# A change to a kernel

A Trainium2 kernel in raw Bass. Each change is traced through the code before it is run; then its result is given, and at the end why.

## The kernel

This version passes the check below. Parts that the changes do not touch are left out, as marked.

~~~python
import concourse.bass as bass
from concourse import mybir
from contextlib import ExitStack
def gated_cross_attention_moe_kernel(nc, x, ctx_tokens, g_xattn, g_ffn, Wq, Wk, Wv, Wo, bo,
                                     gate_w, w1, b1, w2, b2, out):
    f32 = mybir.dt.float32
    f32r = mybir.dt.float32r
    u32 = mybir.dt.uint32
    i32 = mybir.dt.int32
    ALU = mybir.AluOpType
    ACT = mybir.ActivationFunctionType
    AX = mybir.AxisListType.X
    ds = bass.ds
    P = 128
    B, S, D = x.shape
# ... lines 16 to 19 left out
    E, _, F = w1.shape
    TOP = 2
    NT = B * S // P
    TB = S // P
    KD = D // P
    NP = HD // P
    NF = F // P
    HM = H * M
    CH = 512
    NCH = S // CH
    BANK = 512
    NQ = B * TOP
    SCALE = DH ** -0.5
    EPS = 1e-5
    LEAD, LAG = 2, 3
# ... lines 35 to 45 left out
    xt = place("xt", [P, NT, D])
# ... lines 47 to 50 left out
    stats1 = place("stats1", [P, NT, 6])
    stats2 = stats1
    mean1 = place("mean1", [P, NT])
    rstd1 = place("rstd1", [P, NT])
    mean2 = place("mean2", [P, NT])
    rstd2 = place("rstd2", [P, NT])
    ve = place("ve", [P, TB])
    dm = place("dm", [P, TB])
    nu = place("nu", [P, TB])
    half_bits = place("half_bits", [P, TB], i32)
# ... lines 61 to 75 left out
    swt = place("swt", [P, NQ])
# ... lines 77 to 90 left out
    stage_w1 = [place("stage_w1_0", [P, KD, F], at=first2)]
    stage_w2 = [place("stage_w2_0", [P, NF, D], at=first2)]
    w1_hi = [place("w1_hi_0", [P, KD, F], f32r, at=first2)]
    w1_lo = [place("w1_lo_0", [P, KD, F], f32r, at=first2)]
    w2_hi = [place("w2_hi_0", [P, NF, D], f32r, at=first2)]
    w2_lo = [place("w2_lo_0", [P, NF, D], f32r, at=first2)]
# ... lines 97 to 100 left out
    yb = place("yb", [P, 2, D], at=first3)
# ... lines 102 to 116 left out
    w1_hi.append(place("w1_hi_1", [P, KD, F], f32r, at=second2))
    w1_lo.append(place("w1_lo_1", [P, KD, F], f32r, at=second2))
    w2_hi.append(place("w2_hi_1", [P, NF, D], f32r, at=second2))
    w2_lo.append(place("w2_lo_1", [P, NF, D], f32r, at=second2))
# ... lines 121 to 124 left out
    def as_f32(ap):
        return ap.bitcast(f32)
    stack = ExitStack()
    with stack:
        ps = stack.enter_context(nc.psum_tensor("ps", [P, 8, BANK], f32))
        def sem(name):
            return stack.enter_context(nc.semaphore(name))
        ld_ctx, ld_wk, ld_wq, ld_wv, ld_wo = (sem("ld_" + n) for n in ("ctx", "wk", "wq", "wv", "wo"))
        ld_x = [sem(f"ld_x_{b}") for b in range(B)]
        ld_small, ld_b12 = sem("ld_small"), sem("ld_b12")
        ident_ready, zeros_ready, rows_ready = sem("ident_ready"), sem("zeros_ready"), sem("rows_ready")
        tanh_done, tgbo_ready = sem("tanh_done"), sem("tgbo_ready")
        grp_done, grp_act, grp_dve = sem("grp_done"), sem("grp_act"), sem("grp_dve")
        grp_hi = sem("grp_hi")
        stats_done, ln_step = sem("stats_done"), sem("ln_step")
        ln_ready, xc_ready = sem("ln_ready"), sem("xc_ready")
        xn_ready, xT_done, xhi_ready, xlo_ready = (
            sem(n) for n in ("xn_ready", "xT_done", "xhi_ready", "xlo_ready"))
        scores_done, head_done, max_done, sub_done, exp_done, sum_done, recip_done, mul_done = (
            sem(n) for n in ("scores_done", "head_done", "max_done", "sub_done", "exp_done", "sum_done",
                             "recip_done", "mul_done"))
        pT_done, phi_ready, plo_ready, out_done, x1a_done, x1_done = (
            sem(n) for n in ("pT_done", "phi_ready", "plo_ready", "out_done", "x1a_done", "x1_done"))
        y_ready, yT_done, yhi_ready, ylo_ready = (
            sem(n) for n in ("y_ready", "yT_done", "yhi_ready", "ylo_ready"))
# ... lines 150 to 160 stand in the diff
                  + [("A", i) for i in range(8)] + [("vT", i) for i in range(2)]
                  + [("VW", i) for i in range(8)])
        number = {g: n for n, g in enumerate(groups)}
        EARLY = number[("vT", 0)]
        GRP_BANK = {g: n % 8 if n < EARLY else 4 + (n - EARLY) % 3 for n, g in enumerate(groups)}
# ... lines 166 to 173 left out
        def wait_group_read(eng, kind, i):
            who, n = reader[(kind, i)]
            eng.wait_ge(grp_act if who == "act" else grp_dve, n)
        LOGITS = [0, 6]
        STEPS = list(range(-LEAD, NT + LAG))
        Y_FROM = TB + LAG + 1
# ... lines 180 to 186 stand in the diff
                if s < LOOP0:
                    step(s, s % 2)
            with eng.Fori(0, (LOOP1 - LOOP0) // 2) as i:
                step(LOOP0 + i * 2, 0)
                step(LOOP0 + 1 + i * 2, 1)
            for s in STEPS:
                if s >= LOOP1:
                    if s == Y_FROM:
# ... lines 195 to 200 stand in the diff
        def active(t):
            return not isinstance(t, int) or 0 <= t < NT
        def wait_pos(eng, s, v):
            if not isinstance(v, int) or v > 0:
                eng.wait_ge(s, v)
        block = stack.enter_context(nc.Block())
        @block.sync
        def _(sp):
            def load_x(b):
                sp.dma_start(xt[:, b * TB:(b + 1) * TB, :],
                             xf[b * S:(b + 1) * S, :].rearrange("(t p) d -> p t d", p=P)).then_inc(ld_x[b], 16)
            sp.dma_start(ctx_sb[:, :], ctx_tokens.rearrange("b m d -> (b m) d")).then_inc(ld_ctx, 16)
            sp.dma_start(wk_sb[:, :, :], Wk.rearrange("(k p) n -> p k n", p=P)).then_inc(ld_wk, 16)
            sp.dma_start(wq_sb[:, :, :], Wq.rearrange("(k p) n -> p k n", p=P)).then_inc(ld_wq, 16)
            load_x(0)
            sp.dma_start(wv_sb[:, :, :], Wv.rearrange("(k p) n -> p k n", p=P)).then_inc(ld_wv, 16)
            sp.dma_start(wo_sb[:, :, :], Wo.rearrange("(k p) n -> p k n", p=P)).then_inc(ld_wo, 16)
            load_x(1)
            sp.wait_ge(grp_done, len(groups))
            sp.dma_start(b1_sb[:, :], b1).then_inc(ld_b12, 16)
            sp.dma_start(b2_sb[:, :], b2).then_inc(ld_b12, 16)
            for q in range(NQ):
                b, slot = q // TOP, q % TOP
# ... lines 224 to 236 stand in the diff
                             xt[:, ds(i * 2, 2), :]).then_inc(stored, 16)
            sp.wait_ge(stored, 16 * (NT // 2))
        @block.gpsimd
        def _(pool):
            nc.gpsimd.memset(ident[:, :], 0.0).then_inc(zeros_ready, 1)
# ... lines 242 to 247 left out
            for e in range(E):
                last = nc.gpsimd.memset(iota_row[:, e:e + 1], float(e))
            last.then_inc(rows_ready, 1)
            def step(s, par):
                t = s - 1
                if active(t):
# ... lines 254 to 256 left out
                    nc.gpsimd.tensor_tensor(pr, pr, rs[:, q, :].unsqueeze(2).broadcast_to([P, H, M]),
                                            ALU.mult).then_inc(mul_done, 1)
                t = s + LEAD
                if active(t):
                    wait_pos(pool, xT_done, t - 1)
                    tile = xt[:, ds(t, 1), :].rearrange("p o d -> p (o d)")
                    nc.gpsimd.tensor_tensor(xn[:, par, :], tile, mean1[:, ds(t, 1)].broadcast_to([P, D]),
                                            ALU.subtract).then_inc(xc_ready, 1)
                    pool.wait_ge(xc_ready, t + 1)
                    nc.gpsimd.tensor_tensor(xn[:, par, :], xn[:, par, :], rstd1[:, ds(t, 1)].broadcast_to([P, D]),
# ... lines 267 to 272 stand in the diff
            act.dma_start(gg[:, 1:2], g_ffn.rearrange("(o n) -> o n", o=1).broadcast_to([P, 1])).then_inc(ld_small, 16)
            act.dma_start(bo_row[:, :], bo.rearrange("(o n) -> o n", o=1)).then_inc(ld_small, 16)
            act.dma_start(gate_sb[:, :, :], gate_w.rearrange("(k p) e -> p k e", p=P)).then_inc(ld_small, 16)
            def y_high(t, bank, c0, until):
                act.wait_ge(yT_done, until)
                for k in range(KD):
                    last = nc.scalar.activation(yT_hi[:, k, t * P:(t + 1) * P],
                                                ps[:, bank, c0 + k * P:c0 + (k + 1) * P],
                                                ACT.Copy, accum_out=ysum[:, k, t:t + 1])
                last.then_inc(yhi_ready, 1)
            def route(b):
                act.wait_ge(route_sub, b + 1)
                nc.scalar.activation(row[:, 2, :], row[:, 1, :], ACT.Exp).then_inc(route_exp, 1)
            def group(kind, i):
                n = number[(kind, i)]
                bank = ps[:, GRP_BANK[(kind, i)], :]
                if kind in ("kT", "vT") and i % 2 == 0:
# ... lines 290 to 292 left out
                    for h in range(2):
                        r = slice(h * DH, (h + 1) * DH)
                        last = nc.scalar.activation(
                            dst[r, 4 * i:4 * i + 4, :, h * M:(h + 1) * M],
                            bank[r, :].rearrange("p (m b j) -> p m b j", m=4, b=B), ACT.Copy,
                            scale=SCALE if kind == "kT" else 1.0)
                    last.then_inc(grp_act, 1)
                if kind == "wqT" and i % 2 == 0:
                    act.wait_ge(grp_done, n + 1)
                    nc.scalar.activation(wqT[:, 2 * i:2 * i + 2, :],
                                         bank.rearrange("p (m c) -> p m c", m=2), ACT.Copy).then_inc(grp_act, 1)
                if kind == "A":
# ... lines 305 to 307 left out
                    nc.scalar.activation(dst, bank.rearrange("p (m b x) -> p m b x", m=2, b=B),
                                         ACT.Copy).then_inc(grp_hi, 1)
                if kind == "VW":
                    act.wait_ge(grp_done, n + 1)
                    nc.scalar.activation(vw[:, 2 * i:2 * i + 2, 0:D], bank.rearrange("p (m n) -> p m n", m=2),
                                         ACT.Copy, scale=tg[:, 0:1]).then_inc(grp_hi, 1)
# ... lines 314 to 317 left out
            def value_groups():
# ... lines 319 to 321 left out
            def step(s, par):
                t = s - 2
                if active(t):
                    for half in range(2):
                        act.wait_ge(pT_done, 2 * t + half + 1)
                        if half == 0:
                            wait_pos(act, out_done, t - 1)
                        nc.scalar.activation(pT_hi[:, par, 4 * half:4 * half + 4, :],
                                             ps[:, 4 + half, :].rearrange("p (m i) -> p m i", m=4),
                                             ACT.Copy).then_inc(phi_ready, 1)
                for y in norm_tiles(s):
                    y_high(y, 7, y % 2 * D, norm_tiles(s)[-1] + 1)
# ... lines 334 to 339 left out
                if active(t):
# ... lines 341 to 343 left out
                    nc.scalar.activation(xT_hi[:, q, :, :], ps[:, 7, 0:D].rearrange("p (k i) -> p k i", k=KD),
                                         ACT.Copy).then_inc(xhi_ready, 1)
                t = s
                if active(t):
                    act.wait_ge(max_done, t + 1)
                    wait_pos(act, pT_done, 2 * (t - 1))
                    for h in range(H // 2, H):
                        c0 = h * M
                        last = nc.scalar.activation(sx[:, par, c0:c0 + M], ps[:, 2 * par + 1, c0 - BANK:c0 - BANK + M],
                                                    ACT.Exp, bias=mx[:, par, h:h + 1],
# ... lines 354 to 367 stand in the diff
                    if b > 0:
                        act.wait_ge(oTT_done, (b - 1) * (TB // 2) + (c + 1) * (TB // 2 // NCH))
                    for d in range(KD):
                        nc.scalar.activation(oT[:, d, c * CH:(c + 1) * CH], ps[:, 2 * c + d, :], ACT.Identity,
                                             bias=b2sel[:, b, d:d + 1]).then_inc(oT_ready, 1)
            act.sem_inc(gelu_done, FREE_BANKS)
            for q in range(NQ):
                b, slot = q // TOP, q % TOP
                if slot == 0 and b > 0:
# ... lines 377 to 383 stand in the diff
                        act.wait_ge(hlo_ready, n + 1)
                        nc.scalar.activation(gel[:, f % 2, :], ps[:, 4 + f % 2, :], ACT.Gelu,
                                             bias=b1sel[:, b, f, slot:slot + 1]).then_inc(gelu_done, 1)
                        if q + 1 < NQ:
# ... lines 388 to 399 stand in the diff
            ln = [0]
            def link(ins):
# ... lines 402 to 435 stand in the diff
                if kind == "ctxT":
                    dve.wait_ge(grp_done, n + 1)
                    nc.vector.tensor_copy(ctxT[:, :, :], bank[:, 0:D].rearrange("p (k i) -> p k i", k=KD)).then_inc(grp_dve, 1)
                if kind in ("kT", "vT") and i % 2 == 1:
# ... lines 440 to 442 left out
                    for h in range(2):
                        r = slice(h * DH, (h + 1) * DH)
                        last = nc.vector.tensor_scalar(
                            dst[r, 4 * i:4 * i + 4, :, h * M:(h + 1) * M],
                            bank[r, :].rearrange("p (m b j) -> p m b j", m=4, b=B),
                            SCALE if kind == "kT" else 1.0, None, ALU.mult)
# ... lines 449 to 453 left out
                if kind == "A" and i == 3:
                    x_stats(0)
                if kind == "A":
# ... lines 457 to 460 left out
                    nc.vector.tensor_tensor(view[1], bank.rearrange("p (m b x) -> p m b x", m=2, b=B),
                                            as_f32(view[0]), ALU.subtract).then_inc(grp_dve, 1)
                if kind == "VW":
                    dve.wait_ge(grp_hi, 8 + i + 1)
                    nc.vector.scalar_tensor_tensor(vw[:, 2 * i:2 * i + 2, D:2 * D],
                                                   bank.rearrange("p (m n) -> p m n", m=2), tg[:, 0:1],
                                                   as_f32(vw[:, 2 * i:2 * i + 2, 0:D]), ALU.mult,
                                                   ALU.subtract).then_inc(grp_dve, 1)
            for g in groups[:EARLY]:
                group(*g)
            def value_groups():
                dve.wait_ge(tanh_done, 1)
                nc.vector.tensor_scalar(bo_parts[:, 0:D], bo_row[:, :], tg[0:1, 0:1], None, ALU.mult).then_inc(tgbo_ready, 1)
                dve.wait_ge(tgbo_ready, 1)
                nc.vector.scalar_tensor_tensor(bo_parts[:, D:2 * D], bo_row[:, :], tg[0:1, 0:1],
# ... lines 476 to 482 stand in the diff
                t = s - LAG
                if active(t):
                    tile = xt[:, ds(t, 1), :].rearrange("p o d -> p (o d)")
                    dve.wait_ge(out_done, t + 1)
                    nc.vector.tensor_tensor(tile, ps[:, 6, D:2 * D], tile, ALU.add).then_inc(x1a_done, 1)
                    dve.wait_ge(x1a_done, t + 1)
                    nc.vector.tensor_tensor(tile, ps[:, 6, 0:D], tile, ALU.add).then_inc(x1_done, 1)
                    dve.wait_ge(x1_done, t + 1)
                    nc.vector.bn_stats(stats2[:, ds(t, 1), :].rearrange("p o s -> p (o s)"), tile).then_inc(stats_done, 1)
                t = s - 2
                if active(t):
                    for half in range(2):
                        dve.wait_ge(phi_ready, 2 * t + half + 1)
                        nc.vector.tensor_tensor(pT_lo[:, par, 4 * half:4 * half + 4, :],
                                                ps[:, 4 + half, :].rearrange("p (m i) -> p m i", m=4),
                                                as_f32(pT_hi[:, par, 4 * half:4 * half + 4, :]),
                                                ALU.subtract).then_inc(plo_ready, 1)
                t = s - 1
                if active(t):
                    q = (par - 1) % 2
                    dve.wait_ge(exp_done, t + 1)
                    nc.vector.tensor_reduce(sm[:, q, 0:H // 2], sx[:, q, 0:BANK].rearrange("p (h m) -> p h m", m=M),
                                            AX, ALU.add).then_inc(sum_done, 1)
# ... lines 506 to 509 left out
                for y in norm_tiles(s):
                    y_low(y, 7, y % 2 * D, norm_tiles(s)[-1] + 1)
# ... lines 512 to 517 left out
                if active(t):
                    q = (par + 1) % 2
                    dve.wait_ge(xhi_ready, t + 1)
                    nc.vector.tensor_tensor(xT_lo[:, q, :, :], ps[:, 7, 0:D].rearrange("p (k i) -> p k i", k=KD),
                                            as_f32(xT_hi[:, q, :, :]), ALU.subtract).then_inc(xlo_ready, 1)
                t = s
                if active(t):
                    dve.wait_ge(max_done, t + 1)
                    wait_pos(dve, pT_done, 2 * (t - 1))
                    nc.vector.tensor_tensor(sx[:, par, 0:BANK].rearrange("p (h m) -> p h m", m=M),
                                            sc[:, 0:H // 2, :],
# ... lines 529 to 534 stand in the diff
                wait_pos(dve, yT_done, done)
                nc.vector.tensor_scalar(yb[:, t % 2, :], xt[:, t, :], mean2[:, t:t + 1], rstd2[:, t:t + 1],
                                        ALU.subtract, ALU.mult).then_inc(y_ready, 1)
            def y_low(t, bank, c0, until):
                dve.wait_ge(yhi_ready, until)
                nc.vector.tensor_tensor(yT_lo[:, :, t * P:(t + 1) * P],
                                        ps[:, bank, c0:c0 + D].rearrange("p (k i) -> p k i", k=KD),
                                        as_f32(yT_hi[:, :, t * P:(t + 1) * P]), ALU.subtract).then_inc(ylo_ready, 1)
            def norm_begins():
                dve.wait_ge(stats_done, NT + TB)
# ... lines 545 to 564 stand in the diff
                link(nc.vector.reciprocal(row[:, 8, 0:1], row[:, 7, 0:1]))
                link(nc.vector.tensor_scalar(row[:, 9, 0:TOP], row[:, 4, 0:TOP], row[:, 8, 0:1], None, ALU.mult))
                link(nc.vector.tensor_scalar(row[:, 13, 0:TOP], row[:, 9, 0:TOP], tg[0:1, 1:2], None, ALU.mult))
                for slot in range(TOP):
                    last = nc.vector.tensor_scalar(hot[:, slot, :], iota_row[:, :], row[:, 6, slot:slot + 1],
                                                   None, ALU.is_equal)
                link(last)
                link(nc.vector.tensor_scalar(hot[:, TOP, :], hot[:, 0, :], row[:, 13, 0:1], None, ALU.mult))
                nc.vector.scalar_tensor_tensor(hot[:, TOP, :], hot[:, 1, :], row[:, 13, 1:2], hot[:, TOP, :],
                                               ALU.mult, ALU.add).then_inc(hot_ready, 1)
# ... lines 575 to 603 stand in the diff
                nc.vector.tensor_tensor(tiles, ps[:, 6 + pair % 2, :].rearrange("p (t d) -> p t d", t=2), tiles,
                                        ALU.add).then_inc(x2_done, 1)
# ... lines 606 to 612 stand in the diff
                        dve.wait_ge(w2_done, n + 1)
                        nc.vector.tensor_copy(h_hi[:, f % 4, :], gel[:, f % 2, :]).then_inc(hhi_ready, 1)
                        dve.wait_ge(hhi_ready, n + 1)
                        nc.vector.tensor_tensor(h_lo[:, f % 4, :], gel[:, f % 2, :], as_f32(h_hi[:, f % 4, :]),
# ... lines 617 to 634 stand in the diff
            for pair in range(2, NT // 2):
                second_residual(pair)
        @block.tensor
        def _(pe):
            mm = nc.tensor.matmul
# ... lines 640 to 687 left out
            def value_groups():
                for g in groups[EARLY:]:
                    group(*g)
            def step(s, par):
                t = s - 2
                if active(t):
                    pe.wait_ge(mul_done, t + 1)
                    for half in range(2):
                        wait_pos(pe, plo_ready, 2 * t + half - 1)
# ... lines 697 to 701 left out
                for y in norm_tiles(s):
                    pe.wait_ge(xlo_ready, min(s + 1, NT))
                    y_transpose(y, 7, y % 2 * D)
                t = s
                if active(t):
                    pe.wait_ge(xlo_ready, t + 1)
# ... lines 708 to 717 left out
                if active(t):
                    q = (par + 1) % 2
                    pe.wait_ge(xn_ready, t + 1)
                    wait_pos(pe, xlo_ready, t)
                    if len(norm_tiles(s)):
                        pe.wait_ge(ylo_ready, norm_tiles(s)[-1] + 1)
# ... lines 724 to 727 left out
                if active(t):
                    wait_pos(pe, x1_done, t)
# ... lines 730 to 733 left out
                    for m in range(NP):
                        if m % 4 == 0:
                            pe.wait_ge(plo_ready, 2 * t + m // 4 + 1)
                        mm(ps[:, 6, :], pT_hi[:, par, m, :], vw[:, ds(bm + m, 1), :].rearrange("p o n -> p (o n)"),
                           start=False, stop=False)
                        last = mm(ps[:, 6, 0:D], pT_lo[:, par, m, :],
                                  vw[:, ds(bm + m, 1), 0:D].rearrange("p o n -> p (o n)"),
                                  start=False, stop=(m == NP - 1))
                    last.then_inc(out_done, 1)
            def y_transpose(t, bank, c0):
                pe.wait_ge(y_ready, t + 1)
                for k in range(KD):
                    last = nc.tensor.transpose(ps[:, bank, c0 + k * P:c0 + (k + 1) * P],
                                               yb[:, t % 2, k * P:(k + 1) * P], ident[:, :])
                last.then_inc(yT_done, 1)
            def route(b):
                pe.wait_ge(rep_ready, b + 1)
                for k in range(KD):
                    last = mm(ps[0:1, LOGITS[b], 0:E], rep[:, k, b:b + 1], gate_sb[:, k, :],
                              start=(k == 0), stop=(k == KD - 1))
                last.then_inc(logits_done, 1)
            def route_select(b):
                pe.wait_ge(hot_ready, b + 1)
                for r in range(TOP + 1):
                    last = mm(ps[0:E, LOGITS[b], 16 + r:17 + r], hot[:, r, :], ones_row[0:1, 0:1],
                              start=True, stop=True)
                last.then_inc(hotT_done, 1)
                pe.wait_ge(hotT_ready, b + 1)
                pe.wait_ge(ld_b12, 32)
                sel = ps[:, LOGITS[b] + 1, :]
                for f in range(NF):
                    mm(sel[:, f * TOP:(f + 1) * TOP], b1_sb[:, f * P:(f + 1) * P], hotT[:, 0:TOP], start=True, stop=True)
                for k in range(KD):
                    mm(sel[:, 32 + k:33 + k], b2_sb[:, k * P:(k + 1) * P], hotT[:, TOP:TOP + 1], start=True, stop=True)
                mm(sel[:, 64:64 + TOP], ones_row[:, :], row[:, 13, 0:TOP], start=True, stop=True).then_inc(sel_done, 1)
            def route_first():
                pe.wait_ge(sub_done, NT - 1)
# ... lines 771 to 789 stand in the diff
                slot, n = q % TOP, (c + q * NCH) * NF + f
                tok = (c + q // TOP * NCH) * CH
                pe.wait_ge(gelu_done, n + 1)
                for k in range(KD):
                    hi, lo = (w[slot][:, k, f * P:(f + 1) * P] for w in (w1_hi, w1_lo))
                    last = three(ps[:, 4 + f % 2, :], hi, lo, yT_hi[:, k, ds(tok, CH)], yT_lo[:, k, ds(tok, CH)],
                                 k == 0, k == KD - 1)
                last.then_inc(h_done, 1)
            def second_layer(q, c, f):
                slot, n = q % TOP, (c + q * NCH) * NF + f
                if f == 0 and q >= TOP:
                    pe.wait_ge(oT_ready, q // TOP * NCH * KD)
                pe.wait_ge(hlo_ready, n + 1 + FREE_GELS)
                for d in range(KD):
                    hi, lo = (w[slot][:, f, d * P:(d + 1) * P] for w in (w2_hi, w2_lo))
                    acc = ps[:, ds(c * KD + d, 1), :].rearrange("p o n -> p (o n)")
                    last = three(acc, hi, lo, h_hi[:, f % 4, :], h_lo[:, f % 4, :],
                                 slot == 0 and f == 0, slot == TOP - 1 and f == NF - 1)
                last.then_inc(w2_done, 1)
            def back(pair):
                c = pair // (CH // P // 2)
                pe.wait_ge(oT_ready, (c + 1) * KD)
                if pair >= 2:
                    pe.wait_ge(x2_done, pair - 1)
                for j in range(2 * KD):
                    t0 = (2 * pair + j // KD) * P % S
# ... lines 816 to 831 stand in the diff
                    back(0)
                    back(1)
            for pair in range(2, NT // 2):
                back(pair)
# ... lines 836 to 854 left out
~~~

## The check

Each version is built for the chip and then run in the instruction-level simulator with its race detector on. The run must end, and the outputs must be finite and agree with the reference within bounds. A version can fail by a data race, a semaphore race, a deadlock, NaN or inf, wrong values, a read of memory that it has not written, or a refusal by the build. The simulator fills memory that was never written with NaN and refuses most reads of bytes that still belong to an earlier tile.

## Change 1, to the kernel above

~~~diff
--- before.py
+++ after.py
@@ -150,11 +150,24 @@
         rep_ready, logits_done, route_step, route_sub, route_exp, idx_ready, hot_ready, hotT_done, hotT_ready, sel_done, sel_ready = (
             sem(n) for n in ("rep_ready", "logits_done", "route_step", "route_sub", "route_exp", "idx_ready", "hot_ready",
                              "hotT_done", "hotT_ready", "sel_done", "sel_ready"))
-        staged = [sem("staged_0"), sem("staged_1")]
+        staged_w1 = [sem("staged_w1_0"), sem("staged_w1_1")]
+        staged_w2 = [sem("staged_w2_0"), sem("staged_w2_1")]
         w_hi_done, w_lo_done = sem("w_hi_done"), sem("w_lo_done")
         h_done, gelu_done, hhi_ready, hlo_ready, w2_done = (
             sem(n) for n in ("h_done", "gelu_done", "hhi_ready", "hlo_ready", "w2_done"))
         FREE_BANKS, FREE_GELS, FREE_SPLITS = 2, 2, 4
+        PIECES0 = 4
+        Y1_FROM = 5
+        MEANS_AT, LOGITS_AT, PROBS_AT, SELECT_AT = 9, 10, 11, 12
+        def y1_tiles(n):
+            return range(TB + 2 * (n - Y1_FROM), TB + 2 * (n - Y1_FROM) + 2) if Y1_FROM <= n < Y1_FROM + TB // 2 else ()
+        def over_chunks(eng, q, body):
+            if q == 0:
+                for c in range(NCH):
+                    body(c)
+            else:
+                with eng.Fori(0, NCH) as c:
+                    body(c)
         oT_ready, oTT_done, x2_done, stored = (
             sem(n) for n in ("oT_ready", "oTT_done", "x2_done", "stored"))
         groups = ([("ctxT", 0)] + [("kT", i) for i in range(2)] + [("wqT", i) for i in range(4)]
@@ -180,7 +193,8 @@
         ROUTE_AT = Y_FROM + TB // 2
         LOOP0, LOOP1 = LAG + 1, Y_FROM
         assert (LOOP1 - LOOP0) % 2 == 0 and ROUTE_AT == NT
-        def run_steps(eng, step, value_groups=lambda: None, norm_begins=lambda: None, route=lambda: None):
+        def run_steps(eng, step, value_groups=lambda: None, norm_begins=lambda: None, route=lambda: None,
+                      before_last=lambda s: None):
             for s in STEPS:
                 if s == 1:
                     value_groups()
@@ -195,6 +209,8 @@
                         norm_begins()
                     if s == ROUTE_AT:
                         route()
+                    if s > ROUTE_AT:
+                        before_last(s)
                     step(s, s % 2)
         def norm_tiles(s):
             return range(2 * (s - Y_FROM), 2 * (s - Y_FROM) + 2) if isinstance(s, int) and Y_FROM <= s < ROUTE_AT else ()
@@ -224,13 +240,13 @@
                 if q < TOP:
                     sp.wait_ge(*((x1_done, 1) if slot == 0 else (out_done, NT)))
                 else:
-                    sp.wait_ge(w_lo_done, 2 + 2 * NCH * NF * (q - TOP))
+                    sp.wait_ge(w_lo_done, PIECES0 + 2 * NCH * NF * (q - TOP))
                 sp.wait_ge(idx_ready, b + 1)
                 e = sp.value_load(idx[0:1, b, slot:slot + 1], min_val=0, max_val=E - 1)
                 sp.dma_start(stage_w1[slot][:, :, :],
-                             w1[ds(e, 1), :, :].rearrange("o (k p) n -> p (o k) n", p=P)).then_inc(staged[slot], 16)
+                             w1[ds(e, 1), :, :].rearrange("o (k p) n -> p (o k) n", p=P)).then_inc(staged_w1[slot], 16)
                 sp.dma_start(stage_w2[slot][:, :, :],
-                             w2[ds(e, 1), :, :].rearrange("o (k p) n -> p (o k) n", p=P)).then_inc(staged[slot], 16)
+                             w2[ds(e, 1), :, :].rearrange("o (k p) n -> p (o k) n", p=P)).then_inc(staged_w2[slot], 16)
             with sp.Fori(0, NT // 2) as i:
                 sp.wait_ge(x2_done, i + 1)
                 sp.dma_start(out[ds(i * 2 * P, 2 * P), :].rearrange("(t p) d -> p t d", p=P),
@@ -267,6 +283,14 @@
                                             ALU.mult).then_inc(xn_ready, 1)
             pool.wait_ge(ln_ready, 1)
             run_steps(pool, step)
+            pool.wait_ge(ln_ready, 3)
+            for t in range(TB, NT):
+                pool.wait_ge(yT_done, t - 1)
+                nc.gpsimd.tensor_tensor(yb[:, t % 2, :], xt[:, t, :], mean2[:, t:t + 1].broadcast_to([P, D]),
+                                        ALU.subtract).then_inc(xc_ready, 1)
+                pool.wait_ge(xc_ready, NT + t - TB + 1)
+                nc.gpsimd.tensor_tensor(yb[:, t % 2, :], yb[:, t % 2, :], rstd2[:, t:t + 1].broadcast_to([P, D]),
+                                        ALU.mult).then_inc(y_ready, 1)
         @block.scalar
         def _(act):
             act.dma_start(gg[:, 0:1], g_xattn.rearrange("(o n) -> o n", o=1).broadcast_to([P, 1])).then_inc(ld_small, 16)
@@ -354,14 +378,16 @@
                                                     accum_out=sm[:, par, h:h + 1])
                     last.then_inc(head_done, 1)
             run_steps(act, step, value_groups, route=lambda: route(0))
-            act.wait_ge(staged[0], 32)
+            act.wait_ge(staged_w1[0], 16)
+            for half in range(2):
+                cols = slice(half * F // 2, (half + 1) * F // 2)
+                nc.scalar.activation(w1_hi[0][:, :, cols], stage_w1[0][:, :, cols], ACT.Copy).then_inc(w_hi_done, 1)
+            act.wait_ge(staged_w2[0], 16)
             act.wait_ge(sel_ready, 1)
-            nc.scalar.activation(w1_hi[0][:, :, :], stage_w1[0][:, :, :], ACT.Copy).then_inc(w_hi_done, 1)
-            nc.scalar.activation(w2_hi[0][:, :, :], stage_w2[0][:, :, :], ACT.Copy,
-                                 scale=swt[:, 0:1]).then_inc(w_hi_done, 1)
-            for t in range(TB, NT):
-                y_high(t, 6 + t % 2, 0, t + 1)
-            route(1)
+            for half in range(2):
+                rows = slice(half * NF // 2, (half + 1) * NF // 2)
+                nc.scalar.activation(w2_hi[0][:, rows, :], stage_w2[0][:, rows, :], ACT.Copy,
+                                     scale=swt[:, 0:1]).then_inc(w_hi_done, 1)
             def finish(b, chunks):
                 act.wait_ge(w2_done, (b + 1) * TOP * NCH * NF + FREE_SPLITS)
                 for c in chunks:
@@ -377,7 +403,7 @@
                     finish(b - 1, range(NCH))
                 if slot == TOP - 1 and b + 1 < B:
                     act.wait_ge(sel_ready, b + 2)
-                with act.Fori(0, NCH) as c:
+                def chunk(c):
                     for f in range(NF):
                         n = (c + q * NCH) * NF + f
                         act.wait_ge(h_done, n + 1)
@@ -388,12 +414,19 @@
                             nxt = 1 - slot
                             if f == 0:
                                 act.wait_ge(w2_done, q * NCH * NF + FREE_SPLITS)
-                                act.wait_ge(staged[nxt], ((q + 1) // TOP + 1) * 32)
+                                act.wait_ge(staged_w1[nxt], ((q + 1) // TOP + 1) * 16)
+                                act.wait_ge(staged_w2[nxt], ((q + 1) // TOP + 1) * 16)
                             nc.scalar.activation(w1_hi[nxt][:, ds(c, 1), f * P:(f + 1) * P],
                                                  stage_w1[nxt][:, ds(c, 1), f * P:(f + 1) * P],
                                                  ACT.Copy).then_inc(w_hi_done, 1)
                             nc.scalar.activation(w2_hi[nxt][:, f, ds(c * P, P)], stage_w2[nxt][:, f, ds(c * P, P)],
                                                  ACT.Copy, scale=swt[:, q + 1:q + 2]).then_inc(w_hi_done, 1)
+                        if q == 0:
+                            for t in y1_tiles(n):
+                                y_high(t, 6 + t % 2, 0, t + 1)
+                            if n == PROBS_AT:
+                                route(1)
+                over_chunks(act, q, chunk)
             finish(B - 1, range(NCH))
         @block.vector
         def _(dve):
@@ -402,34 +435,38 @@
                 ln[0] += 1
                 ins.then_inc(ln_step, 1)
                 dve.wait_ge(ln_step, ln[0])
-            def norm(b, mean, rstd):
+            def norm(b, mean, rstd, parts=range(4)):
                 tiles = slice(b * TB, (b + 1) * TB)
                 me, ce, mo, co = (stats1[:, tiles, i] for i in (1, 2, 4, 5))
                 m, r = mean[:, tiles], rstd[:, tiles]
                 tt, ts, stt = nc.vector.tensor_tensor, nc.vector.tensor_scalar, nc.vector.scalar_tensor_tensor
-                tt(dm[:, :], me, mo, ALU.subtract)
-                tt(m, me, mo, ALU.add)
-                link(tt(ve[:, :], ce, co, ALU.add))
-                ts(m, m, 0.5, None, ALU.mult)
-                tt(dm[:, :], dm[:, :], dm[:, :], ALU.mult)
-                link(ts(ve[:, :], ve[:, :], 1.0 / D, EPS, ALU.mult, ALU.add))
-                link(stt(ve[:, :], dm[:, :], 0.25, ve[:, :], ALU.mult, ALU.add))
-                link(ts(half_bits[:, :], ve[:, :].bitcast(i32), 1, None, ALU.arith_shift_right))
-                link(ts(r.bitcast(i32), half_bits[:, :], -1.0, float(0x5F3759DF), ALU.mult, ALU.add))
-                for _ in range(3):
-                    link(stt(nu[:, :], ve[:, :], -0.5, r, ALU.mult, ALU.mult))
-                    link(tt(nu[:, :], nu[:, :], r, ALU.mult))
-                    link(stt(r, nu[:, :], 1.5, r, ALU.add, ALU.mult))
-            def x_stats(b):
-                dve.wait_ge(ld_x[b], 16)
-                with dve.Fori(0, TB // 4) as i:
-                    for j in range(4):
-                        t = i * 4 + (b * TB + j)
-                        nc.vector.bn_stats(stats1[:, ds(t, 1), :].rearrange("p o s -> p (o s)"),
-                                           xt[:, ds(t, 1), :].rearrange("p o d -> p (o d)")).then_inc(stats_done, 1)
-                dve.wait_ge(stats_done, (b + 1) * TB)
-                norm(b, mean1, rstd1)
-                dve.sem_inc(ln_ready, 1)
+                if 0 in parts:
+                    tt(dm[:, :], me, mo, ALU.subtract)
+                    tt(m, me, mo, ALU.add)
+                    link(tt(ve[:, :], ce, co, ALU.add))
+                    ts(m, m, 0.5, None, ALU.mult)
+                    tt(dm[:, :], dm[:, :], dm[:, :], ALU.mult)
+                    link(ts(ve[:, :], ve[:, :], 1.0 / D, EPS, ALU.mult, ALU.add))
+                    link(stt(ve[:, :], dm[:, :], 0.25, ve[:, :], ALU.mult, ALU.add))
+                    link(ts(half_bits[:, :], ve[:, :].bitcast(i32), 1, None, ALU.arith_shift_right))
+                    link(ts(r.bitcast(i32), half_bits[:, :], -1.0, float(0x5F3759DF), ALU.mult, ALU.add))
+                for part in (1, 2, 3):
+                    if part in parts:
+                        link(stt(nu[:, :], ve[:, :], -0.5, r, ALU.mult, ALU.mult))
+                        link(tt(nu[:, :], nu[:, :], r, ALU.mult))
+                        link(stt(r, nu[:, :], 1.5, r, ALU.add, ALU.mult))
+            def x_stats(b, parts=range(4)):
+                if 0 in parts:
+                    dve.wait_ge(ld_x[b], 16)
+                    with dve.Fori(0, TB // 4) as i:
+                        for j in range(4):
+                            t = i * 4 + (b * TB + j)
+                            nc.vector.bn_stats(stats1[:, ds(t, 1), :].rearrange("p o s -> p (o s)"),
+                                               xt[:, ds(t, 1), :].rearrange("p o d -> p (o d)")).then_inc(stats_done, 1)
+                    dve.wait_ge(stats_done, (b + 1) * TB)
+                norm(b, mean1, rstd1, parts)
+                if 3 in parts:
+                    dve.sem_inc(ln_ready, 1)
             def group(kind, i):
                 n = number[(kind, i)]
                 bank = ps[:, GRP_BANK[(kind, i)], :]
@@ -476,7 +513,6 @@
                                                as_f32(bo_parts[:, 0:D]), ALU.mult, ALU.subtract).then_inc(tgbo_ready, 1)
                 dve.wait_ge(rows_ready, 1)
                 nc.vector.tensor_copy(one_r[:, :], ones_row[:, :]).then_inc(tgbo_ready, 1)
-                x_stats(1)
                 for g in groups[EARLY:]:
                     group(*g)
             def step(s, par):
@@ -529,6 +565,8 @@
                                             mx[:, par, 0:H // 2].unsqueeze(2).broadcast_to([P, H // 2, M]),
                                             ALU.add).then_inc(sub_done, 1)
                 if isinstance(s, int):
+                    if 1 <= s <= 3:
+                        x_stats(1, [range(2), (2,), (3,)][s - 1])
                     for y in norm_tiles(s + 1):
                         y_tile(y, 2 * (s + 1 - Y_FROM))
             def y_tile(t, done):
@@ -545,20 +583,23 @@
                 norm(0, mean2, rstd2)
                 for y in norm_tiles(Y_FROM):
                     y_tile(y, 0)
-            def route(b):
+            def route_means(b):
                 link(nc.vector.tensor_reduce(rep[:, :, b:b + 1], ysum[:, :, b * TB:(b + 1) * TB], AX, ALU.add))
                 nc.vector.tensor_scalar(rep[:, :, b:b + 1], rep[:, :, b:b + 1], 1.0 / S, None,
                                         ALU.mult).then_inc(rep_ready, 1)
+            def route_max(b):
                 dve.wait_ge(logits_done, b + 1)
                 lg = ps[0:1, LOGITS[b], 0:E]
                 link(nc.vector.tensor_reduce(row[:, 10, 0:1], lg, AX, ALU.max))
                 nc.vector.tensor_scalar(row[:, 1, :], lg, row[:, 10, 0:1], None, ALU.subtract).then_inc(route_sub, 1)
+            def route_probs(b):
                 dve.wait_ge(route_exp, b + 1)
                 link(nc.vector.tensor_reduce(row[:, 11, 0:1], row[:, 2, :], AX, ALU.add))
                 link(nc.vector.reciprocal(row[:, 12, 0:1], row[:, 11, 0:1]))
                 link(nc.vector.tensor_scalar(row[:, 3, :], row[:, 2, :], row[:, 12, 0:1], None, ALU.mult))
                 link(nc.vector.max(row[:, 4, :], row[:, 3, :]))
                 nc.vector.max_index(idx[:, b, :], row[:, 4, :], row[:, 3, :]).then_inc(idx_ready, 1)
+            def route_shares(b):
                 link(nc.vector.tensor_tensor(row[:, 7, 0:1], row[:, 4, 0:1], row[:, 4, 1:2], ALU.add))
                 dve.wait_ge(idx_ready, b + 1)
                 nc.vector.tensor_copy(row[:, 6, :], idx[:, b, :])
@@ -575,29 +616,52 @@
             def route_read(b):
                 dve.wait_ge(hotT_done, b + 1)
                 nc.vector.tensor_copy(hotT[:, :], ps[0:E, LOGITS[b], 16:16 + TOP + 1]).then_inc(hotT_ready, 1)
+            def route_picked(b):
                 dve.wait_ge(sel_done, b + 1)
                 sel = ps[:, LOGITS[b] + 1, :]
                 nc.vector.tensor_copy(b1sel[:, b, :, :], sel[:, 0:NF * TOP].rearrange("p (f q) -> p f q", q=TOP))
                 nc.vector.tensor_copy(b2sel[:, b, :], sel[:, 32:32 + KD])
                 link(nc.vector.tensor_copy(swt[:, b * TOP:(b + 1) * TOP], sel[:, 64:64 + TOP]))
                 dve.sem_inc(sel_ready, 1)
-            run_steps(dve, step, value_groups, norm_begins, lambda: route(0))
-            route_read(0)
-            dve.wait_ge(stats_done, 2 * NT)
-            norm(1, mean2, rstd2)
-            y_tile(TB, TB)
-            y_tile(TB + 1, TB)
-            dve.wait_ge(w_hi_done, 1)
-            nc.vector.tensor_tensor(w1_lo[0][:, :, :], stage_w1[0][:, :, :], as_f32(w1_hi[0][:, :, :]),
-                                    ALU.subtract).then_inc(w_lo_done, 1)
-            dve.wait_ge(w_hi_done, 2)
-            nc.vector.scalar_tensor_tensor(w2_lo[0][:, :, :], stage_w2[0][:, :, :], swt[:, 0:1],
-                                           as_f32(w2_hi[0][:, :, :]), ALU.mult, ALU.subtract).then_inc(w_lo_done, 1)
-            for t in range(TB, NT):
-                if t + 2 < NT:
-                    y_tile(t + 2, t + 1)
-                y_low(t, 6 + t % 2, 0, t + 1)
-            route(1)
+            def route_first():
+                route_means(0)
+                route_max(0)
+                route_probs(0)
+                route_shares(0)
+            def before_last(s):
+                if s == ROUTE_AT + 1:
+                    route_read(0)
+                if s == NT + LAG - 1:
+                    route_picked(0)
+                    for half in range(2):
+                        cols = slice(half * F // 2, (half + 1) * F // 2)
+                        dve.wait_ge(w_hi_done, half + 1)
+                        nc.vector.tensor_tensor(w1_lo[0][:, :, cols], stage_w1[0][:, :, cols],
+                                                as_f32(w1_hi[0][:, :, cols]), ALU.subtract).then_inc(w_lo_done, 1)
+            run_steps(dve, step, value_groups, norm_begins, route_first, before_last)
+            for half in range(2):
+                rows = slice(half * NF // 2, (half + 1) * NF // 2)
+                dve.wait_ge(w_hi_done, 2 + half + 1)
+                nc.vector.scalar_tensor_tensor(w2_lo[0][:, rows, :], stage_w2[0][:, rows, :], swt[:, 0:1],
+                                               as_f32(w2_hi[0][:, rows, :]), ALU.mult,
+                                               ALU.subtract).then_inc(w_lo_done, 1)
+            def along_expert_0(n):
+                if n < 4:
+                    if n == 0:
+                        dve.wait_ge(stats_done, 2 * NT)
+                    norm(1, mean2, rstd2, (n,))
+                if n == 3:
+                    dve.sem_inc(ln_ready, 1)
+                for t in y1_tiles(n):
+                    y_low(t, 6 + t % 2, 0, t + 1)
+                if n == MEANS_AT:
+                    route_means(1)
+                if n == LOGITS_AT:
+                    route_max(1)
+                if n == PROBS_AT:
+                    route_probs(1)
+                if n == SELECT_AT:
+                    route_shares(1)
             def second_residual(pair):
                 tiles = xt[:, 2 * pair:2 * pair + 2, :]
                 dve.wait_ge(oTT_done, pair + 1)
@@ -606,7 +670,7 @@
             dve.sem_inc(hlo_ready, FREE_GELS)
             for q in range(NQ):
                 b, slot = q // TOP, q % TOP
-                with dve.Fori(0, NCH) as c:
+                def chunk(c):
                     for f in range(NF):
                         n = (c + q * NCH) * NF + f
                         dve.wait_ge(gelu_done, n + 1 + FREE_BANKS)
@@ -617,18 +681,22 @@
                                                 ALU.subtract).then_inc(hlo_ready, 1)
                         if q + 1 < NQ:
                             nxt = 1 - slot
-                            dve.wait_ge(w_hi_done, n * 2 + 3)
+                            dve.wait_ge(w_hi_done, PIECES0 + n * 2 + 1)
                             nc.vector.tensor_tensor(w1_lo[nxt][:, ds(c, 1), f * P:(f + 1) * P],
                                                     stage_w1[nxt][:, ds(c, 1), f * P:(f + 1) * P],
                                                     as_f32(w1_hi[nxt][:, ds(c, 1), f * P:(f + 1) * P]),
                                                     ALU.subtract).then_inc(w_lo_done, 1)
-                            dve.wait_ge(w_hi_done, n * 2 + 4)
+                            dve.wait_ge(w_hi_done, PIECES0 + n * 2 + 2)
                             nc.vector.scalar_tensor_tensor(w2_lo[nxt][:, f, ds(c * P, P)],
                                                            stage_w2[nxt][:, f, ds(c * P, P)], swt[:, q + 1:q + 2],
                                                            as_f32(w2_hi[nxt][:, f, ds(c * P, P)]), ALU.mult,
                                                            ALU.subtract).then_inc(w_lo_done, 1)
+                        if q == 0:
+                            along_expert_0(n)
+                over_chunks(dve, q, chunk)
                 if q == 0:
                     route_read(1)
+                    route_picked(1)
                 if q == TOP:
                     second_residual(0)
                     second_residual(1)
@@ -771,19 +839,13 @@
                 pe.wait_ge(head_done, NT - 1)
                 pe.wait_ge(ylo_ready, TB)
                 route(0)
-            run_steps(pe, step, value_groups, route=route_first)
-            route_select(0)
-            pe.wait_ge(x1_done, NT)
-            pe.wait_ge(xlo_ready, NT)
-            pe.wait_ge(ylo_ready, TB)
-            for t in range(TB, NT):
-                if t >= TB + 2:
-                    pe.wait_ge(ylo_ready, t - 1)
-                y_transpose(t, 6 + t % 2, 0)
-            pe.wait_ge(ylo_ready, NT)
-            route(1)
+            def before_last(s):
+                if s == ROUTE_AT + 1:
+                    route_select(0)
+            run_steps(pe, step, value_groups, route=route_first, before_last=before_last)
             pe.wait_ge(sub_done, NT)
             pe.wait_ge(head_done, NT)
+            pe.wait_ge(plo_ready, 2 * NT)
             pe.wait_ge(sel_ready, 1)
             pe.sem_inc(w2_done, FREE_SPLITS)
             def first_layer(q, c, f):
@@ -816,16 +878,36 @@
                     last = nc.tensor.transpose(ps[:, 6 + pair % 2, j * P:(j + 1) * P],
                                                oT[:, j % KD, t0:t0 + P], ident[:, :])
                 last.then_inc(oTT_done, 1)
+            def along_expert_0(n):
+                for t in y1_tiles(n):
+                    if t == TB:
+                        pe.wait_ge(x1_done, NT)
+                        pe.wait_ge(xlo_ready, NT)
+                        pe.wait_ge(ylo_ready, TB)
+                    if t >= TB + 2:
+                        pe.wait_ge(ylo_ready, t - 1)
+                    y_transpose(t, 6 + t % 2, 0)
+                if n == LOGITS_AT:
+                    pe.wait_ge(ylo_ready, NT)
+                    route(1)
             for q in range(NQ):
                 b, slot = q // TOP, q % TOP
-                with pe.Fori(0, NCH) as c:
-                    pe.wait_ge(w_lo_done, q * (2 * NCH * NF) + 2)
+                def chunk(c):
+                    if q > 0:
+                        pe.wait_ge(w_lo_done, q * (2 * NCH * NF) + PIECES0)
                     for f in range(NF):
+                        if q == 0 and c == 0 and f % (NF // 2) == 0:
+                            pe.wait_ge(w_lo_done, f // (NF // 2) + 1)
                         first_layer(q, c, f)
+                        if q == 0:
+                            along_expert_0(c * NF + f)
+                        if q == 0 and c == 0 and f == 2:
+                            pe.wait_ge(w_lo_done, PIECES0)
                         if f >= 2:
                             second_layer(q, c, f - 2)
                     second_layer(q, c, NF - 2)
                     second_layer(q, c, NF - 1)
+                over_chunks(pe, q, chunk)
                 if q == 0:
                     route_select(1)
                 if q == TOP:
~~~

### Trace

1. Hunks in order.
- `staged` splits into `staged_w1`/`staged_w2`; new constants, `y1_tiles`, `over_chunks`.
- `run_steps` gains `before_last`, called for s > ROUTE_AT.
- SP: slot reuse waits `PIECES0 + ...`; each load increments its own semaphore by 16.
- Pool: normalises tiles TB..NT-1 into `yb` (`ln_ready`, `yT_done`, `xc_ready`, `y_ready`).
- ACT: expert 0 weights split in four pieces; `y_high` and `route(1)` move into expert 0.
- DVE: `norm` in parts; `x_stats(1)` spread over steps 1 to 3; routing split; lo pieces in halves; `along_expert_0`.
- PE: `route_select(0)` at step 17; new `plo_ready` wait; batch 1 transposes (banks 6, 7) and `route(1)` inside expert 0; finer weight waits.

2. Sizes. `ROUTE_AT == NT` with Y_FROM = TB+4 gives TB+4+TB/2 = 2·TB for two batches, so TB=8, NT=16, Y_FROM=12, S=1024, NCH=2. Steps run -2..18; the dynamic loop covers 4..11. KD=2 fits the four accumulator banks `c * KD + d`. NF is not printed; 8 is taken, so n is 0..15 in expert 0. `y1_tiles(5..8)` gives 8,9 / 10,11 / 12,13 / 14,15.

3. `x_stats(1)`: may Pool read `rstd1[8]` too early, having waited only `ln_ready` 1? Pool reads tile 8 after `wait_pos(pool, xT_done, t - 1)` = 7. The transpose of tile 6 waits `xlo_ready` 6, whose last increment is tile 5 in DVE step 4. Part 3 ends in step 3 behind its `link`. The chain closes it, and `ld_x[1]` lies earlier on it. `stats1` is also `stats2`: tiles 8..15 are read at step 1, while the first residual statistic is at step 3, tile 0. `stats_done` is 16 at step 1 before residual increments begin. `ve` and `nu` have no other user in steps 1 to 3.

4. Routing of batch 0. DVE at s=16 runs means, max, probs, shares, raising `hot_ready`. PE at s=17 runs `route_select(0)` and waits for `hotT_ready`, given by DVE `route_read(0)` before its step 17. Neither step 16 waits on the other's step 17. Banks 0 and 1: tile 14 used them, and `route_first` waited `sub_done` and `head_done` 15; tile 15 is in banks 2 and 3. `route_picked(0)` at s=18 waits `sel_done` 1, already issued by PE at s=17.

5. Can DVE at s=18 hang on `w_hi_done`? ACT must end its steps: its last active tile is 15 at s=17, needing `pT_done` 32 from PE step 17, which needs DVE step 16. SP's first load needs `x1_done` 1 and `idx_ready` 1 (s=16). So the w1 pieces come without DVE step 18. The w2 pieces wait for `sel_ready` 1, given before DVE waits for pieces. PE step 18 needs `x1_done` 15 and `plo_ready` 32, both from DVE step 17. SP's slot 1 then gets `out_done` 16. No cycle.

6. Does the earlier w1 split overwrite live bytes? `w1_hi_0` and `w1_lo_0` lie at `first2`; the lines defining what lay there earlier are left out. The printed gate for staging in that region is `x1_done` 1, against `out_done` NT for `second2`. Nothing printed shows a late reader there.

7. Weight counts. ACT raises `w_hi_done` to 2 for w1 and 4 for w2; DVE waits 1, 2, 3, 4 in the same order. For n=0 DVE waits 5 and 6; for n=16, 37 and 38; ACT gives 4+2n+1 and 4+2n+2. PE waits `w_lo_done` 1 at f=0 (columns of f 0..3), 4 at f=2 before its first second layer, then 2 at f=4; q=1 waits 36 = 4+32. SP's third load waits 4, so both staging halves are read. ACT's staged thresholds are 16, 32, 32 for q=0, 1, 2, matching loads 1, 2, 2 of their slots. Separate semaphores also leave no two loads of one slot sharing a count.

8. Norm of batch 1. DVE at n=0 waits `stats_done` 32 (16 + 16), and parts 0..3 run at n=0..3; n is a Python int because `over_chunks` unrolls q=0. Each part ends in `link`, then `ln_ready` becomes 3. Pool tile 8 waits `yT_done` 7, freeing `yb[0]` from tile 6; tile 10 waits 9; tile 15 waits 14. `xc_ready` stood at 16 after the steps, so 17 for tile 8 is exact, and 24 for tile 15. `y_ready` goes from 8, by DVE, to 9 by Pool behind `ln_ready` 3, so increments of two engines cannot trade places. Operands are SBUF only, the same broadcast form as in `step`, as the Trainium skill's GPSIMD page requires by denying that engine PSUM.

9. Interleaving in expert 0. PE at n=5 waits `x1_done` 16, `xlo_ready` 16, `ylo_ready` 8, then `y_ready` 9 and 10, which need DVE n=3. DVE n=3 needs gelu 3 and `w2_done` 4, the initial credit. ACT n=5 reads tiles 8, 9; DVE n=5 needs `w2_done` 6, second layers 0 and 1, issued by PE by n=3. PE n=6 waits `ylo_ready` 9 for bank 6 and 10 for bank 7, both from DVE n=5, which needs no later PE work. At n=8 (c=1, f=0) `ylo_ready` 13 and 14 come from DVE n=7, needing second layers through 3. The cycle suspicion fails.

10. Banks. First layers use 4 and 5: the new `pe.wait_ge(plo_ready, 2 * NT)` proves the last probability transposes were read. Accumulators are 0..3; transposes and logits 6, 7. The Trainium skill's PSUM page warns that `first_mm` clears the whole bank's bits; no open group shares a bank with these writes.

11. Routing of batch 1. DVE n=9 means, after `yhi_ready` 16 at n=8; PE n=10 waits `ylo_ready` 16 and `rep_ready` 2; DVE n=10 reads logits; ACT n=11 waits `route_sub` 2; DVE n=11 waits `route_exp` 2; n=12 gives `hot_ready` 2. Each producer precedes its consumer's blocking point. `row[:, 13]`, `hot` and `hotT` were released by `sel_done` 1. After q=0, PE `route_select(1)` pairs with `route_read(1)` and `route_picked(1)`; ACT waits `sel_ready` 2 in q=1.

12. `yb` now lives on during expert 0, beside `gel` and `h_hi`, whose placement lines are left out. `yb` takes the cursor `first3`; no printed overlap is seen.

13. The riskiest new access is Pool's write of `yb` and read of `rstd2`, closed by `pool.wait_ge(ln_ready, 3)` and `pool.wait_ge(yT_done, t - 1)`. Every changed count and chain closes; the remaining doubt is hidden overlays. The forecast is a pass.

Verdict before the run: it passes the check (chance of passing: 79 in 100).

### Result

The version passed the check.

## Why change 1 passed

A near version deadlocked:

~~~text
DeadlockException: Deadlock detected!
simulate(): machine quiescent with 11 timeline(s) still parked — deadlock:
  Core 0: PE waits for DVE, DVE waits for ACT, ACT waits for PE.
  The program has branches, so an instruction said to be still to come may never run.
  Core 0: PE is stuck at I-3766 (EventSemaphore, just before kernel.py:829): hotT_ready (Sem152) is 0 and must be >= 1. DVE I-1907 (TensorCopy, kernel.py:618) would add 1, but comes 2 instructions after I-1903, where DVE is stuck; 1 more instruction would add to it.
[cut]
~~~

From that version to this one:

~~~diff
--- before.py
+++ after.py
@@ -617,4 +617,5 @@
                 dve.wait_ge(hotT_done, b + 1)
                 nc.vector.tensor_copy(hotT[:, :], ps[0:E, LOGITS[b], 16:16 + TOP + 1]).then_inc(hotT_ready, 1)
+            def route_picked(b):
                 dve.wait_ge(sel_done, b + 1)
                 sel = ps[:, LOGITS[b] + 1, :]
@@ -629,6 +630,8 @@
                 route_shares(0)
             def before_last(s):
+                if s == ROUTE_AT + 1:
+                    route_read(0)
                 if s == NT + LAG - 1:
-                    route_read(0)
+                    route_picked(0)
                     for half in range(2):
                         cols = slice(half * F // 2, (half + 1) * F // 2)
@@ -694,4 +697,5 @@
                 if q == 0:
                     route_read(1)
+                    route_picked(1)
                 if q == TOP:
                     second_residual(0)
~~~

The easiest place to break was the batch 0 hand-off in the last steps. With `NT` 16 and `LAG` 3, PE runs `route_select(0)` before its step 17 and blocks there on `pe.wait_ge(hotT_ready, b + 1)`. Everything in PE's step 17 queues behind that wait, including the transposes of tile 15 that raise `pT_done`. ACT needs those for `phi_ready`, and DVE waits on `phi_ready` in its own step 17.

The near version called `route_read(0)` only at `s == NT + LAG - 1`, which is 18, after DVE's step 17. That gives the message's ring: "PE waits for DVE, DVE waits for ACT, ACT waits for PE", with `hotT_ready` 0 at PE and its TensorCopy I-1907 two instructions past DVE's stuck I-1903. The message does not print the other two waits; `phi_ready` and `pT_done` are the likely ones.

Here `if s == ROUTE_AT + 1: route_read(0)` puts the copy ahead of DVE's step 17. Its wait on `hotT_done` needs `hot_ready`, raised by `route_first` at 16, and PE's work through step 16, but not PE's step 17. `route_picked(0)` may stay at 18, since `sel_done` is issued by PE before its step 17. The deciding rule, from the code: a producer must stand on its queue before any wait that depends on the blocked consumer.

On a chip. No chip run of this version is shown, and a pass in the simulator leaves that open.

The trace in hindsight. Step 4 decided it: it pairs PE's `route_select(0)` with DVE's `route_read(0)` "before its step 17", exactly the line the near version lacks. It did not follow the ring through `phi_ready` and `pT_done` that a later call would close.

Step 5 is false in "PE step 18 needs `x1_done` 15 and `plo_ready` 32": `pT_hi[:, par, m, :]`, filled by ACT at t + 2, is read with the same `par`, so tile 15 belongs to PE's step 17. Its line setting `t` is left out; the conclusion stands.

Step 7's last sentence holds only for the w1 and w2 loads of one expert: `staged_w1[0]` counts the w1 loads of both q=0 and q=2, which SP's wait for `w_lo_done` 4 keeps apart.

Steps 6 and 12 rested on left-out placements, and step 2 took `NF` as 8. The pass settles the overlay doubts for the simulator only.

To carry over. When a blocking hand-off is moved between pipeline steps of in-order queues, check that the producer stands before every wait on its own queue that depends, through other engines, on work queued behind the consumer's wait.
